# A change to a kernel

A Trainium2 kernel in Tile for eight cores. Each change is traced through the code before it is run; then its result is given, and at the end why.

## The inputs

From the reference program:

~~~python
kernel_name = 'mk_xattn_ffn_d1_seqx_r8_21a750'
~~~

The reference program's inputs, by name, type and shape, before any split over the cores:

~~~text
x: bfloat16 [16, 128, 256]
ctx_2048: bfloat16 [16, 128, 256]
L0_xattn_Wq: bfloat16 [256, 256]
L0_xattn_Wk: bfloat16 [64, 256]
L0_xattn_Wv: bfloat16 [64, 256]
L0_xattn_Wfc: bfloat16 [256, 256]
L0_xattn_bfc: bfloat16 [256]
L0_ffn_w_router: bfloat16 [256, 16]
L0_ffn_we1: bfloat16 [16, 256, 128]
L0_ffn_we3: bfloat16 [16, 256, 128]
L0_ffn_we2: bfloat16 [16, 128, 256]
L0_ffn_ws1: bfloat16 [256, 512]
L0_ffn_ws3: bfloat16 [256, 512]
L0_ffn_ws2: bfloat16 [512, 256]
~~~

## The kernel

This version passes the check below.

~~~python
from concourse import bass, mybir
BF = mybir.dt.bfloat16
F32 = mybir.dt.float32
ACT = mybir.ActivationFunctionType
ALU = mybir.AluOpType
AX = mybir.AxisListType
ENG = mybir.EngineType
CORES = ("core_a", "core_b", "hbm")
D = 256
E = 16
def input_shard_spec():
    return {
        "x": (CORES, None, None),
        "ctx_2048": (CORES, None, None),
    }
def kernel(tc, ins, outs):
    nc = tc.nc
    out = outs[0]
    with (
        tc.sbuf_pool(name="const", bufs=1) as cp,
        tc.sbuf_pool(name="work", bufs=2) as wp,
        tc.psum_pool(name="big", bufs=2) as pbig,
        tc.psum_pool(name="sm", bufs=3) as psm,
        tc.psum_pool(name="avp", bufs=1) as pav,
    ):
        def ctile(shape, dt, name):
            return cp.tile(shape, dt, name=name)
        xt = ctile([128, 2, D], BF, "xt")
        ct = ctile([128, 2, D], BF, "ct")
        wq = ctile([128, 2, D], BF, "wq")
        wk = ctile([64, D], BF, "wk")
        wv = ctile([64, D], BF, "wv")
        wfc = ctile([128, 2, D], BF, "wfc")
        bfc = ctile([1, D], BF, "bfc")
        wr = ctile([128, 2, E], BF, "wr")
        we1 = ctile([128, E, 2, 128], BF, "we1")
        we3 = ctile([128, E, 2, 128], BF, "we3")
        we2 = ctile([128, E, D], BF, "we2")
        ws1 = ctile([128, 2, 512], BF, "ws1")
        ws3 = ctile([128, 2, 512], BF, "ws3")
        ws2 = ctile([128, 4, D], BF, "ws2")
        nc.sync.dma_start(out=xt[:], in_=ins["x"][:].rearrange("b p d -> p b d"))
        nc.scalar.dma_start(out=ct[:], in_=ins["ctx_2048"][:].rearrange("b p d -> p b d"))
        nc.sync.dma_start(out=wk[:], in_=ins["L0_xattn_Wk"][:])
        nc.sync.dma_start(out=wq[:], in_=ins["L0_xattn_Wq"][:].rearrange("(t p) d -> p t d", p=128))
        nc.scalar.dma_start(out=wv[:], in_=ins["L0_xattn_Wv"][:])
        ident = ctile([128, 128], BF, "ident")
        mk4 = ctile([128, 4, 4], F32, "mk4")
        mask = ctile([128, 4], F32, "mask")
        nhalf = ctile([128, 1], F32, "nhalf")
        ones = ctile([1, 128], BF, "ones")
        dummy = ctile([1, 1], F32, "dummy")
        vaug = ctile([128, 2, 8, 9], BF, "vaug")
        def dma_weights():
            nc.sync.dma_start(out=wfc[:], in_=ins["L0_xattn_Wfc"][:].rearrange("(t p) d -> p t d", p=128))
            nc.sync.dma_start(out=bfc[:], in_=ins["L0_xattn_bfc"][:].unsqueeze(0))
            nc.sync.dma_start(out=wr[:], in_=ins["L0_ffn_w_router"][:].rearrange("(p t) e -> p t e", t=2))
            nc.sync.dma_start(out=ws1[:], in_=ins["L0_ffn_ws1"][:].rearrange("(p t) h -> p t h", t=2))
            nc.sync.dma_start(out=ws3[:], in_=ins["L0_ffn_ws3"][:].rearrange("(p t) h -> p t h", t=2))
            nc.sync.dma_start(out=ws2[:], in_=ins["L0_ffn_ws2"][:].rearrange("(t p) d -> p t d", p=128))
            for q in range(4):
                es = slice(4 * q, 4 * q + 4)
                nc.sync.dma_start(out=we1[:, es], in_=ins["L0_ffn_we1"][es].rearrange("e (p t) h -> p e t h", t=2))
                nc.sync.dma_start(out=we3[:, es], in_=ins["L0_ffn_we3"][es].rearrange("e (p t) h -> p e t h", t=2))
                nc.sync.dma_start(out=we2[:, es], in_=ins["L0_ffn_we2"][es].rearrange("e p d -> p e d"))
        dma_weights()
        def w(shape, dt, tag, bufs=2):
            return wp.tile(shape, dt, name=tag, tag=tag, bufs=bufs)
        def sm(shape, dt, name):
            return psm.tile(shape, dt, name=name, tag="sm")
        def stats(src, tag):
            st = w([128, 6], F32, "st" + tag)
            mv = w([128, 2], F32, "mv" + tag)
            rs = w([128, 1], F32, "rs" + tag)
            nc.vector.bn_stats(st[:], src)
            nc.vector.bn_aggr(mv[:], st[:])
            nc.vector.tensor_scalar_add(rs[:], mv[:, 1:2], 1e-5)
            nc.gpsimd.tensor_tensor(out=rs[:], in0=rs[:], in1=nhalf[:], op=ALU.pow)
            return mv, rs
        def flat(t):
            return t[:].rearrange("p a b -> p (a b)")
        ctT = ctile([128, 2, 2, 128], BF, "ctT")
        wkT = ctile([128, 2, 8, 4, 8], BF, "wkT")
        wvT = ctile([128, 2, 64], BF, "wvT")
        wqT = ctile([128, 2, 2, 128], BF, "wqT")
        wfcT = ctile([128, 2, 2, 128], BF, "wfcT")
        kTm = ctile([128, 2, 2, 4, 128], BF, "kTm")
        qT = ctile([128, 2, 2, 128], BF, "qT")
        mask_b = mask[:].unsqueeze(2).broadcast_to([128, 4, 128])
        def ctx_T(b, copy):
            ps = sm([128, 2, 128], BF, "ctps")
            for kt in range(2):
                nc.tensor.transpose(ps[:, kt], ct[:, b, kt * 128:(kt + 1) * 128], ident[:])
            copy(ctT[:, b], ps[:])
        def wk_T():
            ps = sm([128, 2, 64], BF, "wkps")
            for kt in range(2):
                nc.tensor.transpose(ps[:, kt], wk[:, kt * 128:(kt + 1) * 128], ident[0:64, 0:64])
            for kt in range(2):
                nc.vector.tensor_copy(wkT[:, kt], ps[:, kt].rearrange("p (g d) -> p g d", d=8)
                                      .unsqueeze(2).broadcast_to([128, 8, 4, 8]))
        def wv_T():
            ps = sm([128, 2, 64], BF, "wvps")
            for kt in range(2):
                nc.tensor.transpose(ps[:, kt], wv[:, kt * 128:(kt + 1) * 128], ident[0:64, 0:64])
            nc.vector.tensor_copy(wvT[:], ps[:])
        def wq_T(ft):
            ps = sm([128, 2, 128], BF, "wqps")
            for kt in range(2):
                nc.tensor.transpose(ps[:, kt], wq[:, ft, kt * 128:(kt + 1) * 128], ident[:])
            nc.scalar.copy(wqT[:, ft], ps[:])
        def wfc_T():
            ps = sm([128, 4, 128], BF, "wfps")
            for i in range(4):
                nc.tensor.transpose(ps[:, i], wfc[:, i % 2, (i // 2) * 128:(i // 2 + 1) * 128], ident[:])
            nc.vector.tensor_copy(wfcT[:].rearrange("p a b c -> p (a b c)"), flat(ps))
        def v_proj(b):
            ps = sm([128, 64], F32, "vps")
            for kt in range(2):
                nc.tensor.matmul(ps[:], lhsT=ctT[:, b, kt], rhs=wvT[:, kt], start=kt == 0, stop=kt == 1)
            nc.vector.tensor_copy(vaug[:, b, :, 0:8], ps[:].rearrange("p (g d) -> p g d", d=8))
        def k_mm(ps, b, gs):
            for kt in range(2):
                nc.tensor.matmul(ps, lhsT=wkT[:, kt, gs * 4:(gs + 1) * 4].rearrange("p g r d -> p (g r d)"),
                                 rhs=ctT[:, b, kt], start=kt == 0, stop=kt == 1)
        def k_proj0(gs):
            ps = sm([128, 128], F32, "kps")
            k_mm(ps[:], 0, gs)
            if gs == 0:
                nc.vector.tensor_tensor(out=kTm[:, 0, 0, 0:2], in0=ps[:].unsqueeze(1).broadcast_to([128, 2, 128]),
                                        in1=mask_b[:, 0:2], op=ALU.mult)
                for hh in (2, 3):
                    nc.scalar.activation(out=kTm[:, 0, 0, hh], in_=ps[:], func=ACT.Copy, scale=mask[:, hh:hh + 1])
            else:
                nc.vector.tensor_tensor(out=kTm[:, 0, gs], in0=ps[:].unsqueeze(1).broadcast_to([128, 4, 128]),
                                        in1=mask_b, op=ALU.mult)
        def k_proj1():
            ps = sm([128, 2, 128], F32, "kps1")
            for gs in range(2):
                k_mm(ps[:, gs], 1, gs)
            kt1 = w([128, 2, 128], BF, "kt1", bufs=1)
            nc.vector.tensor_copy(kt1[:], ps[:])
            for gs in range(2):
                nc.gpsimd.tensor_tensor(out=kTm[:, 1, gs], in0=kt1[:, gs].unsqueeze(1).broadcast_to([128, 4, 128]),
                                        in1=mask_b, op=ALU.mult)
        xnTs = {}
        def x_norm(b, mv, rs):
            xn = w([128, D], BF, "xn")
            nc.vector.tensor_scalar(out=xn[:], in0=xt[:, b], scalar1=mv[:, 0:1], scalar2=rs[:],
                                    op0=ALU.subtract, op1=ALU.mult)
            ps = sm([128, 2, 128], BF, "xnps")
            for kt in range(2):
                nc.tensor.transpose(ps[:, kt], xn[:, kt * 128:(kt + 1) * 128], ident[:])
            xnT = w([128, 2, 128], BF, "xnT")
            nc.vector.tensor_copy(xnT[:], ps[:])
            xnTs[b] = xnT
        def q_proj(b, gs):
            ps = sm([128, 128], F32, "qps")
            for kt in range(2):
                nc.tensor.matmul(ps[:], lhsT=wqT[:, gs, kt], rhs=xnTs[b][:, kt], start=kt == 0, stop=kt == 1)
            nc.vector.tensor_copy(qT[:, b, gs], ps[:])
        exs = {}
        avs = {}
        def scores(b, c):
            gs, gp = divmod(c, 2)
            sc = pbig.tile([128, 2, 4, 128], F32, name="sc", tag="big")
            for hh in range(4):
                for j in range(2):
                    r = 32 * (gp * 2 + j)
                    nc.tensor.matmul(sc[:, j, hh], lhsT=kTm[r:r + 32, b, gs, hh], rhs=qT[r:r + 32, b, gs],
                                     start=True, stop=True)
            ex = w([128, 8, 128], BF, "ex", bufs=3)
            nc.scalar.activation(out=flat(ex), in_=sc[:].rearrange("p a b c -> p (a b c)"), func=ACT.Exp,
                                 scale=8 ** -0.5)
            exs[b, c] = ex
        def av(b, c):
            if c == 0:
                avs[b] = pav.tile([128, 32, 9], F32, name="av", tag="av")
            for j in range(2):
                for hh in range(4):
                    nc.tensor.matmul(avs[b][:, c * 8 + j * 4 + hh], lhsT=exs[b, c][:, j * 4 + hh],
                                     rhs=vaug[:, b, c * 2 + j], start=True, stop=True)
        oTs = {}
        def attn_out(b):
            t = avs[b]
            rec = w([128, 32], F32, "rec")
            nc.vector.reciprocal(rec[:], t[:, :, 8])
            o = w([128, 32, 8], BF, "o")
            nc.vector.tensor_tensor(out=o[:], in0=t[:, :, 0:8], in1=rec[:].unsqueeze(2).broadcast_to([128, 32, 8]),
                                    op=ALU.mult)
            ps = sm([128, 2, 128], BF, "ops")
            for gs in range(2):
                nc.tensor.transpose(ps[:, gs], o[:, gs * 16:(gs + 1) * 16].rearrange("p a b -> p (a b)"), ident[:])
            oT = w([128, 2, 128], BF, "oT")
            nc.vector.tensor_copy(oT[:], ps[:])
            oTs[b] = oT
        xs, xTs, cws, fpss = {}, {}, {}, {}
        def fc_pre(b):
            fps = sm([128, D], F32, "fps")
            nc.tensor.matmul(fps[:], lhsT=ident[:], rhs=xt[:, b], start=True, stop=False)
            nc.tensor.matmul(fps[:], lhsT=ones[:], rhs=bfc[:], start=False, stop=False)
            fpss[b] = fps
        def fc(b):
            fps = fpss[b]
            for kt in range(2):
                nc.tensor.matmul(fps[:], lhsT=oTs[b][:, kt], rhs=wfcT[:, kt].rearrange("p a b -> p (a b)"),
                                 start=False, stop=kt == 1)
            st = stats(fps[:], "f")
            x1 = w([128, D], F32, "x1")
            nc.vector.tensor_copy(x1[:], fps[:])
            xs[b] = x1
            return st
        def ln2(b, mv, rs):
            xn = w([128, 128, 2], BF, "xn2")
            nc.vector.tensor_scalar(out=flat(xn), in0=xs[b][:], scalar1=mv[:, 0:1],
                                    scalar2=rs[:], op0=ALU.subtract, op1=ALU.mult)
            ps = sm([128, 2, 128], BF, "x2ps")
            for kt in range(2):
                nc.tensor.transpose(ps[:, kt], xn[:, :, kt], ident[:])
            xT = w([128, 2, 128], BF, "xT")
            nc.vector.tensor_copy(xT[:], ps[:])
            xTs[b] = xT
        def router(b):
            xT = xTs[b]
            lps = sm([128, E], F32, "lps")
            for kt in range(2):
                nc.tensor.matmul(lps[:], lhsT=xT[:, kt], rhs=wr[:, kt], start=kt == 0, stop=kt == 1)
            lg = w([128, E], F32, "lg")
            nc.vector.tensor_copy(lg[:], lps[:])
            m8 = w([128, 8], F32, "m8")
            nc.vector.max(m8[:], lg[:])
            nhm = w([128, 1], F32, "nhm")
            nc.vector.tensor_scalar_mul(nhm[:], m8[:, 0:1], -0.5)
            th = w([128, E], F32, "th")
            nc.scalar.activation(out=th[:], in_=lg[:], func=ACT.Tanh, scale=0.5, bias=nhm[:])
            nc.vector.memset(m8[:, 4:8], 3e38)
            mr = w([128, E], F32, "mr")
            nc.vector.match_replace(mr[:], m8[:], lg[:], -3e38)
            den = w([128, E], F32, "den")
            nc.vector.tensor_scalar(out=den[:], in0=th[:], scalar1=-1.0, scalar2=1.0, op0=ALU.mult, op1=ALU.add)
            nc.vector.reciprocal(den[:], den[:])
            ew = w([128, E], F32, "ew")
            nc.vector.scalar_tensor_tensor(out=ew[:], in0=th[:], scalar=1.0, in1=den[:], op0=ALU.add, op1=ALU.mult)
            es = w([128, E], F32, "es")
            ssum = w([128, 1], F32, "ssum")
            nc.vector.scalar_tensor_tensor(out=es[:], in0=mr[:], scalar=-3e38, in1=ew[:], op0=ALU.is_equal,
                                           op1=ALU.mult, accum_out=ssum[:])
            nc.vector.reciprocal(ssum[:], ssum[:])
            cw = w([128, E], BF, "cw")
            nc.vector.tensor_scalar(out=cw[:], in0=es[:], scalar1=ssum[:], scalar2=0.8, op0=ALU.mult, op1=ALU.mult)
            cws[b] = cw
        hps, gts, yps_, ys = {}, {}, {}, {}
        def H(i):
            b, q = divmod(i, 5)
            q -= 1
            hp = pbig.tile([128, 2, 4, 128], F32, name="hp", tag="big")
            for u in range(4):
                for v in range(2):
                    for kt in range(2):
                        lw = (ws1, ws3)[v][:, kt, u * 128:(u + 1) * 128] if q < 0 else (we1, we3)[v][:, 4 * q + u, kt]
                        nc.tensor.matmul(hp[:, v, u], lhsT=lw, rhs=xTs[b][:, kt], start=kt == 0, stop=kt == 1)
            sl = w([128, 512], BF, "sl")
            nc.scalar.activation(out=sl[:], in_=hp[:, 0].rearrange("p a b -> p (a b)"), func=ACT.Silu)
            h3 = hp[:, 1].rearrange("p a b -> p (a b)")
            g1 = w([128, 4, 128], BF, "g1", bufs=4)
            if q < 0:
                nc.vector.scalar_tensor_tensor(out=flat(g1), in0=h3, scalar=0.2, in1=sl[:], op0=ALU.mult, op1=ALU.mult)
                gts[i] = g1
            else:
                nc.vector.tensor_tensor(out=flat(g1), in0=h3, in1=sl[:], op=ALU.mult)
                gts[i] = g1
        def C(i):
            b, q = divmod(i, 5)
            q -= 1
            if q < 0:
                return
            cps = sm([128, 4, 128], F32, "cps")
            for u in range(4):
                e = 4 * q + u
                nc.tensor.matmul(cps[:, u], lhsT=cws[b][:, e:e + 1].broadcast_to([128, 128]), rhs=ident[:],
                                 start=True, stop=True)
            cb = w([128, 512], BF, "cb")
            nc.scalar.copy(cb[:], flat(cps))
            g = w([128, 4, 128], BF, "g")
            nc.vector.tensor_tensor(out=flat(g), in0=flat(gts[i]), in1=cb[:], op=ALU.mult)
            gts[i] = g
        def O(i):
            b, q = divmod(i, 5)
            q -= 1
            if q < 0:
                yps_[b] = pav.tile([128, D], F32, name="yps", tag="av")
            for u in range(4):
                rw = ws2[:, u] if q < 0 else we2[:, 4 * q + u]
                nc.tensor.matmul(yps_[b][:], lhsT=gts[i][:, u], rhs=rw, start=(q < 0 and u == 0),
                                 stop=(q == 3 and u == 3))
            if q == 3:
                y = w([128, D], BF, "yo")
                nc.vector.tensor_tensor(out=y[:], in0=yps_[b][:], in1=xs[b][:], op=ALU.add)
                ys[b] = y
        if True:
            nc.gpsimd.memset(ident[:], 0.0)
            nc.gpsimd.affine_select(out=ident[:], in_=ident[:], compare_op=ALU.not_equal, fill=1.0,
                                    base=0, pattern=[[-1, 128]], channel_multiplier=1)
            nc.gpsimd.memset(mk4[:], 1.0)
            nc.gpsimd.affine_select(out=mk4[:], in_=mk4[:], compare_op=ALU.is_ge, fill=0.0,
                                    base=0, pattern=[[-32, 4], [-8, 4]], channel_multiplier=1)
            nc.gpsimd.affine_select(out=mk4[:], in_=mk4[:], compare_op=ALU.is_ge, fill=0.0,
                                    base=7, pattern=[[32, 4], [8, 4]], channel_multiplier=-1)
            nc.vector.memset(dummy[:], 0.0)
            nc.scalar.activation(out=dummy[:], in_=dummy[:], func=ACT.Exp)
            nc.vector.memset(nhalf[:], -0.5)
            nc.vector.memset(ones[:], 1.0)
            nc.vector.memset(vaug[:], 1.0)
            nc.vector.tensor_reduce(out=mask[:], in_=mk4[:].rearrange("p g h -> p h g"), axis=AX.X, op=ALU.add)
            st0 = stats(xt[:, 0], "a")
            ctx_T(0, nc.scalar.copy)
            wk_T()
            x_norm(0, *st0)
            wq_T(0)
            k_proj0(0)
            q_proj(0, 0)
            scores(0, 0)
            scores(0, 1)
            wq_T(1)
            q_proj(0, 1)
            k_proj0(1)
            scores(0, 2)
            scores(0, 3)
            st1 = stats(xt[:, 1], "a")
            ctx_T(1, nc.vector.tensor_copy)
            x_norm(1, *st1)
            k_proj1()
            q_proj(1, 0)
            q_proj(1, 1)
            wv_T()
            v_proj(0)
            v_proj(1)
            wfc_T()
            av(0, 0)
            av(0, 1)
            av(0, 2)
            scores(1, 0)
            scores(1, 1)
            fc_pre(0)
            av(0, 3)
            attn_out(0)
            st0 = fc(0)
            scores(1, 2)
            ln2(0, *st0)
            scores(1, 3)
            router(0)
            av(1, 0)
            av(1, 1)
            av(1, 2)
            H(0)
            av(1, 3)
            attn_out(1)
            fc_pre(1)
            st1 = fc(1)
            ln2(1, *st1)
            H(1)
            router(1)
            O(0)
            C(1)
            H(2)
            for i in range(3, 12):
                O(i - 2)
                if i - 1 < 10:
                    C(i - 1)
                if i < 10:
                    H(i)
        every = [cp.tile([128, 8, D], BF, name=f"every{b}") for b in range(2)]
        with tc.collective(replica_groups=[list(range(8))], shared_outs=[every[0][:], every[1][:]], sems=2) as cc:
            for b in range(2):
                cc.remote_dma_broadcast_einops(every[b][:], ys[b][:], remote_sem=cc.sems[b], repeat="R p f -> S p R f")
            for b in range(2):
                cc.wait_inc(cc.sems[b], 16, acquire=[every[b][:]])
        ov = out[:].rearrange("(r b) p d -> b p r d", b=2)
        for b in range(2):
            nc.sync.dma_start(out=ov[b], in_=every[b][:])
~~~

## The check

Each version is built for the chip and then run in the instruction-level simulator with its race detector on. The run must end, and the outputs must be finite and agree with the reference within bounds. A version can fail by a data race, a semaphore race, a deadlock, NaN or inf, wrong values, a read of memory that it has not written, or a refusal by the build. The simulator fills memory that was never written with NaN and refuses most reads of bytes that still belong to an earlier tile. Tile gives a tile its slot at its first write; tiles of one tag take their slots in the order in which the code first writes them, while other ready work may be reordered; a deadlock over slots is found when the kernel is built.

## Change 1, to the kernel above

~~~diff
--- before.py
+++ after.py
@@ -39,11 +39,12 @@
         ws1 = ctile([128, 2, 512], BF, "ws1")
         ws3 = ctile([128, 2, 512], BF, "ws3")
         ws2 = ctile([128, 4, D], BF, "ws2")
-        nc.sync.dma_start(out=xt[:], in_=ins["x"][:].rearrange("b p d -> p b d"))
+        nc.sync.dma_start(out=xt[:, 0], in_=ins["x"][0])
         nc.scalar.dma_start(out=ct[:], in_=ins["ctx_2048"][:].rearrange("b p d -> p b d"))
         nc.sync.dma_start(out=wk[:], in_=ins["L0_xattn_Wk"][:])
         nc.sync.dma_start(out=wq[:], in_=ins["L0_xattn_Wq"][:].rearrange("(t p) d -> p t d", p=128))
-        nc.scalar.dma_start(out=wv[:], in_=ins["L0_xattn_Wv"][:])
+        nc.sync.dma_start(out=xt[:, 1], in_=ins["x"][1])
+        nc.sync.dma_start(out=wv[:], in_=ins["L0_xattn_Wv"][:])
         ident = ctile([128, 128], BF, "ident")
         mk4 = ctile([128, 4, 4], F32, "mk4")
         mask = ctile([128, 4], F32, "mask")
@@ -74,8 +75,8 @@
             rs = w([128, 1], F32, "rs" + tag)
             nc.vector.bn_stats(st[:], src)
             nc.vector.bn_aggr(mv[:], st[:])
-            nc.vector.tensor_scalar_add(rs[:], mv[:, 1:2], 1e-5)
-            nc.gpsimd.tensor_tensor(out=rs[:], in0=rs[:], in1=nhalf[:], op=ALU.pow)
+            nc.gpsimd.scalar_tensor_tensor(out=rs[:], in0=mv[:, 1:2], scalar=1e-5, in1=nhalf[:], op0=ALU.add,
+                                           op1=ALU.pow)
             return mv, rs
         def flat(t):
             return t[:].rearrange("p a b -> p (a b)")
@@ -87,11 +88,11 @@
         kTm = ctile([128, 2, 2, 4, 128], BF, "kTm")
         qT = ctile([128, 2, 2, 128], BF, "qT")
         mask_b = mask[:].unsqueeze(2).broadcast_to([128, 4, 128])
-        def ctx_T(b, copy):
+        def ctx_T(b):
             ps = sm([128, 2, 128], BF, "ctps")
             for kt in range(2):
                 nc.tensor.transpose(ps[:, kt], ct[:, b, kt * 128:(kt + 1) * 128], ident[:])
-            copy(ctT[:, b], ps[:])
+            nc.scalar.copy(ctT[:, b], ps[:])
         def wk_T():
             ps = sm([128, 2, 64], BF, "wkps")
             for kt in range(2):
@@ -104,11 +105,16 @@
             for kt in range(2):
                 nc.tensor.transpose(ps[:, kt], wv[:, kt * 128:(kt + 1) * 128], ident[0:64, 0:64])
             nc.vector.tensor_copy(wvT[:], ps[:])
-        def wq_T(ft):
-            ps = sm([128, 2, 128], BF, "wqps")
-            for kt in range(2):
-                nc.tensor.transpose(ps[:, kt], wq[:, ft, kt * 128:(kt + 1) * 128], ident[:])
-            nc.scalar.copy(wqT[:, ft], ps[:])
+        wqps = []
+        def wq_T():
+            ps = pbig.tile([128, 2, 1024], BF, name="wqps", tag="big")
+            for ft in range(2):
+                for kt in range(2):
+                    nc.tensor.transpose(ps[:, ft, kt * 128:(kt + 1) * 128], wq[:, ft, kt * 128:(kt + 1) * 128],
+                                        ident[:])
+            wqps.append(ps)
+        def wq_copy(ft):
+            nc.scalar.copy(wqT[:, ft].rearrange("p a b -> p (a b)"), wqps[0][:, ft, 0:256])
         def wfc_T():
             ps = sm([128, 4, 128], BF, "wfps")
             for i in range(4):
@@ -123,17 +129,19 @@
             for kt in range(2):
                 nc.tensor.matmul(ps, lhsT=wkT[:, kt, gs * 4:(gs + 1) * 4].rearrange("p g r d -> p (g r d)"),
                                  rhs=ctT[:, b, kt], start=kt == 0, stop=kt == 1)
-        def k_proj0(gs):
-            ps = sm([128, 128], F32, "kps")
-            k_mm(ps[:], 0, gs)
-            if gs == 0:
-                nc.vector.tensor_tensor(out=kTm[:, 0, 0, 0:2], in0=ps[:].unsqueeze(1).broadcast_to([128, 2, 128]),
-                                        in1=mask_b[:, 0:2], op=ALU.mult)
-                for hh in (2, 3):
-                    nc.scalar.activation(out=kTm[:, 0, 0, hh], in_=ps[:], func=ACT.Copy, scale=mask[:, hh:hh + 1])
-            else:
-                nc.vector.tensor_tensor(out=kTm[:, 0, gs], in0=ps[:].unsqueeze(1).broadcast_to([128, 4, 128]),
-                                        in1=mask_b, op=ALU.mult)
+        kps0 = []
+        def k_proj0():
+            ps = pbig.tile([128, 2, 512], F32, name="kps", tag="big")
+            for gs in range(2):
+                k_mm(ps[:, gs, 0:128], 0, gs)
+            kps0.append(ps)
+        def k_mask_dve(gs, h0, h1):
+            nc.vector.tensor_tensor(out=kTm[:, 0, gs, h0:h1],
+                                    in0=kps0[0][:, gs, 0:128].unsqueeze(1).broadcast_to([128, h1 - h0, 128]),
+                                    in1=mask_b[:, h0:h1], op=ALU.mult)
+        def k_mask_act(gs, hh):
+            nc.scalar.activation(out=kTm[:, 0, gs, hh], in_=kps0[0][:, gs, 0:128], func=ACT.Copy,
+                                 scale=mask[:, hh:hh + 1])
         def k_proj1():
             ps = sm([128, 2, 128], F32, "kps1")
             for gs in range(2):
@@ -148,17 +156,26 @@
             xn = w([128, D], BF, "xn")
             nc.vector.tensor_scalar(out=xn[:], in0=xt[:, b], scalar1=mv[:, 0:1], scalar2=rs[:],
                                     op0=ALU.subtract, op1=ALU.mult)
+            return xn
+        def xn_T(b, xn):
             ps = sm([128, 2, 128], BF, "xnps")
             for kt in range(2):
                 nc.tensor.transpose(ps[:, kt], xn[:, kt * 128:(kt + 1) * 128], ident[:])
             xnT = w([128, 2, 128], BF, "xnT")
             nc.vector.tensor_copy(xnT[:], ps[:])
             xnTs[b] = xnT
-        def q_proj(b, gs):
+        def q_mm(ps, b, gs):
+            for kt in range(2):
+                nc.tensor.matmul(ps, lhsT=wqT[:, gs, kt], rhs=xnTs[b][:, kt], start=kt == 0, stop=kt == 1)
+        def q_proj0(gs):
             ps = sm([128, 128], F32, "qps")
-            for kt in range(2):
-                nc.tensor.matmul(ps[:], lhsT=wqT[:, gs, kt], rhs=xnTs[b][:, kt], start=kt == 0, stop=kt == 1)
-            nc.vector.tensor_copy(qT[:, b, gs], ps[:])
+            q_mm(ps[:], 0, gs)
+            nc.vector.tensor_copy(qT[:, 0, gs], ps[:])
+        def q_proj1():
+            ps = sm([128, 2, 128], F32, "qps1")
+            for gs in range(2):
+                q_mm(ps[:, gs], 1, gs)
+            nc.vector.tensor_copy(qT[:, 1], ps[:])
         exs = {}
         avs = {}
         def scores(b, c):
@@ -297,7 +314,7 @@
                 y = w([128, D], BF, "yo")
                 nc.vector.tensor_tensor(out=y[:], in0=yps_[b][:], in1=xs[b][:], op=ALU.add)
                 ys[b] = y
-        if True:
+        with tc.manual_schedule(engines={ENG.PE, ENG.Activation, ENG.DVE, ENG.Pool}):
             nc.gpsimd.memset(ident[:], 0.0)
             nc.gpsimd.affine_select(out=ident[:], in_=ident[:], compare_op=ALU.not_equal, fill=1.0,
                                     base=0, pattern=[[-1, 128]], channel_multiplier=1)
@@ -313,62 +330,67 @@
             nc.vector.memset(vaug[:], 1.0)
             nc.vector.tensor_reduce(out=mask[:], in_=mk4[:].rearrange("p g h -> p h g"), axis=AX.X, op=ALU.add)
             st0 = stats(xt[:, 0], "a")
-            ctx_T(0, nc.scalar.copy)
+            ctx_T(0)
             wk_T()
-            x_norm(0, *st0)
-            wq_T(0)
-            k_proj0(0)
-            q_proj(0, 0)
+            xn0 = x_norm(0, *st0)
+            k_proj0()
+            wq_T()
+            wq_copy(0)
+            k_mask_act(0, 2)
+            k_mask_act(0, 3)
+            k_mask_dve(0, 0, 2)
+            xn_T(0, xn0)
+            q_proj0(0)
+            wq_copy(1)
+            st1 = stats(xt[:, 1], "a")
+            ctx_T(1)
+            k_mask_dve(1, 0, 4)
+            q_proj0(1)
             scores(0, 0)
+            xn1 = x_norm(1, *st1)
+            k_proj1()
             scores(0, 1)
-            wq_T(1)
-            q_proj(0, 1)
-            k_proj0(1)
+            wv_T()
+            xn_T(1, xn1)
             scores(0, 2)
+            v_proj(0)
+            q_proj1()
             scores(0, 3)
-            st1 = stats(xt[:, 1], "a")
-            ctx_T(1, nc.vector.tensor_copy)
-            x_norm(1, *st1)
-            k_proj1()
-            q_proj(1, 0)
-            q_proj(1, 1)
-            wv_T()
-            v_proj(0)
+            av(0, 0)
             v_proj(1)
+            av(0, 1)
+            scores(1, 0)
             wfc_T()
-            av(0, 0)
-            av(0, 1)
             av(0, 2)
-            scores(1, 0)
+            av(0, 3)
             scores(1, 1)
             fc_pre(0)
-            av(0, 3)
             attn_out(0)
+            scores(1, 2)
             st0 = fc(0)
-            scores(1, 2)
+            av(1, 0)
+            scores(1, 3)
+            av(1, 1)
             ln2(0, *st0)
-            scores(1, 3)
+            av(1, 2)
             router(0)
-            av(1, 0)
-            av(1, 1)
-            av(1, 2)
             H(0)
             av(1, 3)
             attn_out(1)
+            H(1)
             fc_pre(1)
             st1 = fc(1)
-            ln2(1, *st1)
-            H(1)
-            router(1)
+            H(2)
             O(0)
             C(1)
-            H(2)
+            ln2(1, *st1)
+            router(1)
             for i in range(3, 12):
-                O(i - 2)
+                if i < 10:
+                    H(i)
                 if i - 1 < 10:
                     C(i - 1)
-                if i < 10:
-                    H(i)
+                O(i - 2)
         every = [cp.tile([128, 8, D], BF, name=f"every{b}") for b in range(2)]
         with tc.collective(replica_groups=[list(range(8))], shared_outs=[every[0][:], every[1][:]], sems=2) as cc:
             for b in range(2):
~~~

### Trace

1. The hunks in order.
- Loads: `xt` arrives as two DMAs, `xt[:, 0]` and `xt[:, 1]`, and `wv` moves to the sync queue.
- `stats`: the add and the pow become one Pool `scalar_tensor_tensor` on `mv`, `nhalf`, `rs`.
- `ctx_T`: the copy is always on ScalarE.
- `wq_T`: one `[128, 2, 1024]` BF tile, tag `big`, with separate `wq_copy(ft)`.
- `k_proj0`: one `[128, 2, 512]` F32 tile, tag `big`, with masking split into `k_mask_dve` and `k_mask_act`.
- `x_norm` is split into `x_norm` and `xn_T`; `q_proj` into `q_proj0` and `q_proj1`.
- `if True:` becomes `tc.manual_schedule(...)` over PE, Activation, DVE and Pool, and the call order changes.

2. Loads. `ins["x"][0]` is `[128, 256]` and matches `xt[:, 0]`; index 1 fills the other half. `fc_pre` and `x_norm` read `xt[:, b]`, so both halves have a writer. `wv` is still written once, before `wv_T`. Nothing is lost.

3. `stats`. The result is `(mv[:, 1:2] + 1e-5) pow nhalf`, which equals the old two instructions. All operands are SBUF F32 `[128, 1]`, so the rule that Pool cannot touch PSUM holds, for `stats(fps[:], "f")` too, because there only `bn_stats` on VectorE reads `fps`. `nhalf` is set by `nc.vector.memset(nhalf[:], -0.5)` before the first `stats`. Is this two-operator form legal on Pool? The Trainium skill does not say; a Pool pow with a tensor operand was already used. A small build risk stays.

4. PSUM space. `big` tiles were `2*4*128*4` = 4096 bytes, two banks. `wqps` is `2*1024*2` = 4096 bytes and `kps` is `2*512*4` = 4096. Two slots make four banks, `sm` three, `av` one: eight, unchanged.

5. Banks inside the new tiles. `wqps[:, ft]` starts at byte 2048·ft, so each `ft` has its own bank; the two transposes cover bytes 0..255 and 256..511 with unit step and even runs, the form in which the skill's PSUM page says each element lands at its own address. `wq_copy(ft)` reads `0:256`, exactly the written part. `kps[:, gs, 0:128]` likewise has a bank per `gs`, so the second `start` clears no bits of the first. In `q_proj1` both `gs` share a bank, but group 0 has ended before group 1 starts, and clearing bits leaves data.

6. Can ScalarE and VectorE meet on bank 0 of `kps`? `k_mask_act(0, 2)` and `(0, 3)` and `k_mask_dve(0, 0, 2)` all read it. The PSUM page makes two reads by different engines a collision. Tile orders same-bank pairs of two engines within a tensor, so ScalarE's reads come first and VectorE waits. No overlap.

7. Values. `kTm[:, 0, 0]` gets heads 0, 1 from VectorE and 2, 3 from ScalarE; `kTm[:, 0, 1]` gets 0..3 from `k_mask_dve(1, 0, 4)`. The slice `mask_b[:, h0:h1]` is `[128, h1-h0, 128]`. `wqT[:, ft]` flattened is kt-major, as `q_mm` reads it.

8. Are producers ahead of consumers in the new order? `wq_copy(0)` precedes `q_proj0(0)`; `wq_copy(1)` and `k_mask_dve(1, 0, 4)` precede `q_proj0(1)` and `scores(0, 2)`. `ctx_T(1)` precedes `k_proj1`; `xn_T(1, xn1)` precedes `q_proj1`; `wv_T` precedes `v_proj(0)`, which precedes `av(0, 0)`. `v_proj(1)` precedes `av(1, 0)`. `wfc_T` precedes `fc(0)`. `ln2(0)` precedes `H(0)`, `router(0)` precedes `C(1)`, `ln2(1)` and `router(1)` precede `H(5)` and `C(6)`. Complete.

9. Slots of `big` under fixed engine order. First writes: `kps`, `wqps`, sc(0,0), sc(0,1), and so on. Every `kps` reader stands before sc(0,0), the last being `k_mask_dve(1, 0, 4)`; `wq_copy(1)`, the last reader of `wqps`, is also before. Every later `sc` or `hp` is read inside its own function.

10. Slots of `sm`. All tiles except `fps` are written and read inside one function. `fps` lives from `fc_pre` to `fc`; for b=0 only `ops` comes between, for b=1 nothing. Three slots suffice.

11. Slot of `av`, one buffer: avs[0] ends in `attn_out(0)`, before `av(1, 0)`. avs[1] ends in `attn_out(1)`, before `O(0)`. yps_[0] ends in `O(4)` at i=6; `O(5)` comes at i=7.

12. Slots of `ex`, `bufs=3`. Four `ex` tiles, (0,0) to (0,3), are written before `av(0, 0)` in the text. The exp of `scores(0, 3)` on ScalarE therefore waits for `av(0, 0)`, which is later in the text. Does that close a ring? On PE, the `scores(0, 3)` matmuls need sc's slot, freed by exp(0,1); then `av(0, 0)` needs exs[0,0], vaug[0] and the free `av` bank. None depends on exp(0,3). So PE passes on, frees the slot, and ScalarE resumes. What ScalarE holds up behind it comes after: VectorE and Pool have nothing that PE needs for `av(0, 0)` beyond `v_proj(0)`, whose copy is earlier. A ring exists only if the block imposes one order across engines; the `engines={...}` argument suggests an order per engine, though the defining lines are left out.

13. Later `ex`: (1,0) needs `av(0, 1)`, (1,1) needs `av(0, 2)`, (1,2) needs `av(0, 3)`, (1,3) needs `av(1, 0)`; each stands before its `scores`. Only (0,3) runs ahead.

14. Expert loop, `g1` with four slots, `g` with two. Before the loop: H(0), H(1), H(2), O(0), C(1). At i=3: H(3), C(2), O(1), so H(3) takes the fourth `g1`. At i=4: H(4) reuses slot 0, read by O(0) already; C(3) reuses the `g` of C(1), read by O(1). At i=7: H(7), C(6), O(5). At i=9: H(9) finds the slot of H(5) free, read by O(5) at i=7. At i=11: O(9) only, since C(10) and H(11) are guarded. Except for i=0, which has no C(0), O(i) reads `gts[i]` after C(i). This drains without a stall.

15. Work tags with two slots: `xn`, `xnT`, `sta`, `mva`, `rsa`, `xT`, `x1`, `cw`, `yo` hold one tile per b, so two suffice. `kt1` is used once. The split of `x_norm` keeps `xn0` and `xn1` in separate slots.

16. Weighing. No race, stale read or wrong index was found. The riskiest new access is exp(0,3) into the fourth `ex` under a fixed order; `av(0, 0)` placed after `v_proj(0)`, with no need of exp(0,3), closes it for per-engine order. Remaining doubts are a deadlock if the order is global, and the Pool instruction's legality. The forecast is a pass.

Verdict before the run: it passes the check (chance of passing: 77 in 100).

### Result

The version was refused by the build.

~~~text
ValueError: I-181: Engine Pool is invalid for TensorScalarPtr instruction. Must be DVE. A scalar_tensor_tensor runs only on the Vector engine (DVE), and the compiler refuses the program. Use nc.vector.scalar_tensor_tensor
~~~

## Trying a fix

The build refuses a `TensorScalarPtr` instruction on Pool and names its source, a `scalar_tensor_tensor`, which runs only on the Vector engine. The change put one there: `stats` now calls `nc.gpsimd.scalar_tensor_tensor` to form `(mv[:, 1:2] + 1e-5) pow nhalf`. Step 3 raised the legality of this form only as a doubt. The other printed `scalar_tensor_tensor` calls, in `router` and `H`, are on `nc.vector`. A repair has to supply the same `rs` from instructions their engines accept. Moving the fused call to VectorE would follow the message, but no printed code runs a pow there. The add on VectorE and the two-tensor pow on Pool both stand in the version that passed, so only this one statement goes back; the rest of the change stays.

~~~diff
--- before.py
+++ after.py
@@ -76,6 +76,6 @@
             nc.vector.bn_stats(st[:], src)
             nc.vector.bn_aggr(mv[:], st[:])
-            nc.gpsimd.scalar_tensor_tensor(out=rs[:], in0=mv[:, 1:2], scalar=1e-5, in1=nhalf[:], op0=ALU.add,
-                                           op1=ALU.pow)
+            nc.vector.tensor_scalar_add(rs[:], mv[:, 1:2], 1e-5)
+            nc.gpsimd.tensor_tensor(out=rs[:], in0=rs[:], in1=nhalf[:], op=ALU.pow)
             return mv, rs
         def flat(t):
~~~

The refused instruction is gone and both replacements already passed the build. The add follows `bn_aggr` on VectorE, Pool then raises it, and `x_norm` or `ln2` reads it later, so the fixed order gains no cycle. No tile or byte is added. The remaining risk is a fault hidden by the early refusal, chiefly in `tc.manual_schedule`: `exp` of `scores(0, 3)` waits for `av(0, 0)`, which is safe if order is kept per engine. Chance of passing: 85 in 100.

The patched version passed the check.

The run confirms that the build accepts `stats` with the two restored instructions and that the rest of the change, the manual schedule included, passes the check; the patched version was not run on a chip. The patch cures the fault for the check. It gives up the fusion of add and power into one Pool instruction. The place the message offers, `nc.vector.scalar_tensor_tensor`, keeps one instruction, but no run tested its power on VectorE.

## Why change 1 failed

The rule that decides the case comes from the message: a `scalar_tensor_tensor` runs only on the Vector engine. Operand memory plays no part, since `mv`, `nhalf` and `rs` are all SBUF tiles. Before the change these lines were protected because the addition was a VectorE instruction and the power a two-tensor Pool instruction, each on an engine the build accepts.

On a chip. The build refuses this version, so no program exists and nothing reaches a chip.

The trace in hindsight. Step 3 is where the trace went wrong. It asked "Is this two-operator form legal on Pool?" and left "A small build risk" because "a Pool pow with a tensor operand was already used". That earlier Pool instruction was a `tensor_tensor`, a different instruction, and so no evidence for this one.

The printed code gave a hint: all three other uses, two in `router` and one in `H`, are `nc.vector.scalar_tensor_tensor`, and no Pool use stood in the passing kernel. The sign is weak, because it states no ban, but with no Pool use to point to, the question called for more weight than a small risk.

Step 16 named the fourth `ex` tile as the riskiest new access. The patched version keeps that order and passed, so the feared deadlock did not occur. The lines that define `tc.manual_schedule` are not printed, so it remains an inference that the order is kept per engine. Step 11's `av` handover from `attn_out(1)` to `O(0)` also stands unchanged in the patched version.

To carry over. When a change moves or fuses work into an instruction on another engine, check that this very instruction is legal there; a different instruction with the same ALU operator on that engine is no evidence. A `scalar_tensor_tensor` must be issued on the Vector engine.
